# A change to a kernel

A Trainium2 kernel in raw Bass. Each change is traced through the code before it is run; then its result is given, and at the end why.

## The inputs

From the reference program:

~~~python
kernel_name = 'mk_decoder_preln_d2_seqx_r4_b05f59'
~~~

The reference program's inputs, by name, type and shape:

~~~text
x: float32 [8, 256, 512]
ctx_2048: float32 [8, 256, 512]
L0_attn_W_qkv: float32 [512, 1536]
L0_attn_W_o: float32 [512, 512]
L0_xattn_time_decay: float32 [512]
L0_xattn_time_first: float32 [512]
L0_ffn_weight: float32 [512, 512]
L1_attn_qkv_w: float32 [1536, 512]
L1_attn_proj_w: float32 [512, 512]
L1_attn_proj_b: float32 [512]
L1_xattn_wq: float32 [512, 512]
L1_xattn_bq: float32 [512]
L1_xattn_wkv: float32 [1024, 512]
L1_xattn_bkv: float32 [1024]
L1_xattn_wp: float32 [512, 512]
L1_xattn_bp: float32 [512]
L1_ffn_gate_w: float32 [512, 8]
L1_ffn_w0: float32 [8, 512, 1024]
L1_ffn_w1: float32 [8, 512, 1024]
L1_ffn_wo: float32 [8, 1024, 512]
L1_ffn_decoder_segment_ids: int32 [4, 512]
L1_ffn_decoder_positions: int32 [4, 512]
~~~

## The kernel

This version passes the check below. Parts that the changes do not touch are left out, as marked.

~~~python
from contextlib import ExitStack
import concourse.bass as bass
from concourse import mybir
import numpy as np
F32 = mybir.dt.float32
F32R = mybir.dt.float32r
BF16 = mybir.dt.bfloat16
I32 = mybir.dt.int32
U32 = mybir.dt.uint32
ALU = mybir.AluOpType
ACT = mybir.ActivationFunctionType
AX = mybir.AxisListType
P = 128
NB, T, D = 8, 256, 512
TT = T // P
NT = NB * TT
KT_D = D // P
# ... lines 18 to 23 left out
SLOT_TILES = NT * 2 + NE - 1
# ... lines 25 to 64 left out
class Chain:
    def __init__(self, eng, sem):
        self.eng, self.sem, self.n = eng, sem, 0
    def fresh(self):
        self.eng.sem_clear(self.sem)
        self.n = 0
# ... lines 71 to 74 left out
class Attention:
    T_LAG, V_LAG = 2, 3
    def __init__(self, name, sem, items, banded=False, causal=False):
# ... lines 78 to 82 left out
        for i in range(self.units):
            before, between, after = items.get(i, ((), (), ()))
# ... lines 85 to 88 left out
        self.place, self.lead, self.ahead = {}, [], [0, 0, 0]
# ... lines 90 to 100 left out
        self.free = [sem(f"{name}_work{k}_free") for k in range(3)]
# ... lines 102 to 106 left out
        self.probs_ready = sem(f"{name}_probs_ready")
        self.pv_done = sem(f"{name}_pv_done")
        self.on_ready = sem(f"{name}_on_ready")
        self.x_done = sem(f"{name}_x_done")
        if banded:
            self.edge_ready = sem(f"{name}_edge_ready")
            self.keys_ready = sem(f"{name}_keys_ready")
            self.biased = sem(f"{name}_biased")
# ... lines 115 to 119 left out
    def keys(self, t):
        if self.banded:
            return (0 if t == 0 else P - WIN), NK1
        return 0, (P * (t + 1) if self.causal else T)
# ... lines 124 to 127 left out
    def use(self, b, kind, index):
        off, bank, pos, ahead = self.place[(kind, index)]
        if isinstance(b, int) and b - off < 0:
            return ahead
        return (b - off) * self.per[bank] + self.ahead[bank] + pos
    def by_scalar(self, kind, index):
        if kind == "k":
            return not self.banded
        return kind in ("T0", "turn", "wx") or (kind == "x" and (index == 0 or self.causal))
    def bank(self, kind, index):
        return self.place[(kind, index)][1]
    def run(self, eng, order, work, pass_on, mine=lambda kind, index: True, head=None):
        for kind, index, _, _ in self.lead:
            if mine(kind, index):
                work(kind, index, 0)
        def batch(b):
            if head is not None:
                head(b)
            for i, step in enumerate(self.plan):
                if isinstance(b, int) and not any(0 <= b + op[2] < NB for s in self.plan[i:] for op in s):
                    return
                for kind, index, off, bank in order(b, i, step):
                    d = b + off
                    if not isinstance(b, int) or 0 <= d < NB:
                        work(kind, index, d)
                    elif bank is not None:
                        pass_on(kind, index, bank, self.use(d, kind, index))
        for b in range(self.reach):
            batch(b)
        with eng.Fori(self.reach, NB - 1) as b:
            batch(b)
# ... lines 159 to 166 stand in the diff
        self.stats_ready = sem("cross_stats_ready")
        self.rstd_ready = sem("cross_rstd_ready")
        self.xn_ready = sem("cross_xn_ready")
        self.scores_full = sem("cross_scores_full")
        self.scores_done = sem("cross_scores_done")
        self.turned_full = sem("cross_turned_full")
        self.probs_ready = sem("cross_probs_ready")
        self.pv_full = sem("cross_pv_full")
        self.pv_done = sem("cross_pv_done")
        self.on_ready = sem("cross_on_ready")
        self.x_done = sem("cross_x_done")
        self.biased = sem("cross_biased")
        self.q_scaled = sem("cross_q_scaled")
        self.q_high = sem("cross_q_high")
        self.q_low = sem("cross_q_low")
        self.k_high = sem("cross_k_high")
        self.k_low = sem("cross_k_low")
        self.top_high = sem("cross_top_high")
        self.top_low = sem("cross_top_low")
        self.top_rows = sem("cross_top_rows")
        self.ones_ready = sem("cross_ones_ready")
# ... lines 188 to 216 stand in the diff
        body(b, b + 1)
    body(NB - 1, None)
def over_steps(eng, step):
    pairs = (NB - 3) // 2
    with_number = lambda s: step(s, s % 2, s < NB, s + 1 < NB, 1 <= s <= NB, s >= 2)
# ... lines 222 to 224 left out
        for par in range(2):
            step(m * 2 + par, par, True, True, True, True)
    for s in range(2 * pairs + 2, NB + 2):
        with_number(s)
def decoder(nc, x_in, ctx_t, w_qkv0, w_o0, decay, first, w_ffn, w_qkv1, w_p1, b_p1, w_q, b_q, w_kv,
# ... lines 230 to 232 left out
    with ExitStack() as ctx:
# ... lines 234 to 241 left out
        X = sb("X", [P, NT, D])
        W_at = nc.sbuf_base
        W = sb("W", [P, 24576])
# ... lines 245 to 275 left out
        NEG_EXP, FIRST, BQ, BK, SWQ = 0, 4, 8, 12, 16
# ... lines 277 to 279 left out
        QT = area(scr, 2048, KT_D, T)
        V = area(scr, 5120, TT, D)
        KT = area(scr, 6144, 2, T)
# ... lines 283 to 294 left out
        QST = [parts_of(f"query_rows_{k}", W_at, 8192 + 4096 * k, NH0, T) for k in range(2)]
        KST = [parts_of(f"key_rows_{k}", scr_at, 4096 * k, NH0, T) for k in range(2)]
        cV = [[area(W, 16384 + 528 * (2 * k + n), NH0, DH0 + 1) for n in range(TT)] for k in range(2)]
        cV[1][1] = area(scr, 14080, NH0, DH0 + 1)
        QF = area(W, 17968, T)
# ... lines 300 to 306 left out
        QH, QL, KHi, KLo = (parts_of(n, scr_at, 12032 + 512 * k, 2, T)
# ... lines 308 to 365 left out
        def ln_stats(dve, ch, st, b):
            for t in range(TT):
                last = dve.bn_stats(stats[:, t, :], X[:, bass.ds(TT * b + t, 1), :].rearrange("p a d -> p (a d)"))
            ch.done(last)
            for t in range(TT):
                last = dve.bn_aggr(mv[:, t, :], stats[:, t, :])
            ch.done(last)
            ch.done(dve.tensor_scalar(veps, mv[:, :, 1], LN_EPS, None, ALU.add))
            dve.tensor_scalar(rstd.bitcast(I32), veps.bitcast(I32), -0.5, 1597463007.0, ALU.mult,
                              ALU.add).then_inc(st.stats_ready, 1)
        def ln_newton(pool, ch, st, b):
            pool.wait_ge(st.stats_ready, b + 1)
            for n in range(3):
                ch.done(pool.tensor_tensor(newton, rstd, rstd, ALU.mult))
                ch.done(pool.tensor_tensor(newton, newton, veps, ALU.mult))
                ch.done(pool.tensor_scalar(newton, newton, -0.5, 1.5, ALU.mult, ALU.add))
                last = pool.tensor_tensor(rstd, rstd, newton, ALU.mult)
                if n < 2:
                    ch.done(last)
            last.then_inc(st.rstd_ready, 1)
        def ln_apply(dve, st, b, t, xn=xn):
# ... lines 387 to 410 left out
        def dve_wkv(dve, ch, kind, n, b):
# ... lines 412 to 420 left out
            elif kind == "exponents":
                c = n
                if c == 0:
                    for t in range(TT):
                        bank = causal.bank("wx", t)
                        dve.wait_ge(causal.free[bank], causal.use(b, "wx", t) + 1)
# ... lines 427 to 433 left out
            elif kind == "limits" and n == 0:
                dve.tensor_scalar(E1B, Fb, 0.0, None, ALU.min)
                ch.done(dve.tensor_scalar(E2B, Fb, 0.0, None, ALU.max))
                dve.sem_inc(wkv["exps_in"], 1)
# ... lines 438 to 464 left out
            elif kind == "y":
                ch.done(dve.tensor_tensor(Vc, NUM, DEN, ALU.mult))
                dve.sem_inc(wkv["y_ready"], 1)
        def pool_wkv_values(pool, ch, b):
# ... lines 469 to 471 left out
            pool.sem_inc(wkv["ev_ready"], 1)
# ... lines 473 to 501 left out
        def pe_attention(pe, st, w_in, w_out):
            KH = KH0 if st.causal else KH1
            def copied(b, items, fill=None):
# ... lines 505 to 507 left out
                for bank in range(3):
                    mine = [(order, count) for k, order, count in counts if k == bank]
                    if mine:
                        count = max(mine, key=lambda x: x[0])[1]
                        if not (isinstance(count, int) and count == 0):
                            pe.wait_ge(st.free[bank], count)
            def turn_probs(b, u, k):
# ... lines 515 to 520 left out
                pe.wait_ge(st.probs_ready, b * st.units + (u + 1))
# ... lines 522 to 526 left out
            def scores(b, u):
                t, w, j, h0 = st.unit(u)
                k0, nk = st.keys(t)
                if t == 0 and h0 == 0:
                    copied(b, [("q", j)] if st.banded else [("q", j), ("k", j)])
                    if st.banded:
                        pe.wait_ge(st.keys_ready, b * KT_D + (j + 1))
                queries = QT[:, j, t * P:(t + 1) * P]
                if st.causal and t == 0:
                    last = pe.matmul(ps[:, 2 * (u % 2), :], queries, KH[:, j, 0:4, 0:P], start=True, stop=True)
                else:
                    for a in range(2):
                        h = h0 + 2 * a
                        keys = KH[:, j, h:h + 2, k0:k0 + nk]
                        o = ps[:, 2 * (u % 2) + a, 0:2 * nk]
                        last = pe.matmul(o, queries, keys, start=True, stop=not st.banded)
                        if st.banded:
                            last = pe.matmul(o, ident_b, outside[:, t, :, :].rearrange("p h k -> p (h k)"),
                                             start=False, stop=True)
                last.then_inc(st.scores_ready, 1)
            def values(b, u):
                t, w, j, h0 = st.unit(u)
                needed = [(f"T{k}", u) for k in range(len(st.blocks(t)))]
                if w == 0:
                    pe.wait_ge(st.on_ready, b * TT + (t + 1))
# ... lines 552 to 568 left out
            def turn(o, src):
                return pe_turn(pe, o, src, ident)
            def work(kind, n, b):
# ... lines 572 to 602 left out
                elif kind == "turn":
                    pe.wait_ge(st.on_ready, b * TT + (n + 2))
# ... lines 605 to 610 left out
            def pass_on(kind, n, bank, use):
                if use > 0:
                    pe.wait_ge(st.free[bank], use)
                pe.sem_inc(st.full[bank], 1)
            st.run(pe, lambda b, i, step: step, work, pass_on)
        def consumer(eng, st):
            def full(kind, n, b):
                eng.wait_ge(st.full[st.bank(kind, n)], st.use(b, kind, n) + 1)
                return ps[:, WORK + st.bank(kind, n), :]
            def pass_on(kind, n, bank, use):
                eng.wait_ge(st.full[bank], use + 1)
                eng.sem_inc(st.free[bank], 1)
            return full, pass_on
        def by_head(act, o, j):
            for r in range(4):
                g = slice(32 * r, 32 * r + 32)
                last = act.copy(KH0[g, j, r, :], o[g, 0:T])
            return last
        def act_attention(act, ch, st):
            KH = KH0 if st.causal else KH1
            full, pass_on = consumer(act, st)
            def exponentials(b, u):
# ... lines 633 to 639 left out
                last.then_inc(st.probs_ready, 1)
            def work(kind, n, b):
# ... lines 642 to 657 left out
                last.then_inc(st.free[st.bank(kind, n)], 1)
            def order(b, i, step):
                at = [op[0] for op in step].index("V")
                s = [op for op in step if op[0] == "S"]
                mine = [[op for op in part if st.by_scalar(*op[0:2])] for part in (step[:at], step[at:])]
# ... lines 663 to 666 left out
        def dve_attention(dve, ch, st):
            full, pass_on = consumer(dve, st)
            dve.sem_inc(st.on_ready, 1)
# ... lines 670 to 672 left out
            def maxima(b, u):
# ... lines 674 to 687 left out
                dve.tensor_reduce(negmax[:, u % 2, :], sp, AX.X, ALU.max, negate=True).then_inc(st.negmax_ready, 1)
            def normalise_out(b, t):
# ... lines 690 to 695 left out
                last.then_inc(st.on_ready, 1)
            def residual(b, t, o):
                xt = X[:, bass.ds(b * TT + t, 1), :].rearrange("p a d -> p (a d)")
                if not st.causal:
                    dve.wait_ge(st.biased, b * TT + (t + 1))
                ch.done(dve.tensor_tensor(xt, xt, o, ALU.add))
                dve.sem_inc(st.free[st.bank("proj", t)], 1)
                dve.sem_inc(st.x_done, 1)
            def work(kind, n, b):
# ... lines 705 to 720 left out
                scale = float(st.dh) ** -0.5
                if kind == "proj":
                    return residual(b, n, o)
                if kind == "wy":
                    xt = X[:, bass.ds(b * TT + n, 1), :].rearrange("p a d -> p (a d)")
                    ch.done(dve.tensor_tensor(xt, xt, o, ALU.add))
                    dve.sem_inc(st.free[st.bank(kind, n)], 1)
                    dve.sem_inc(wkv["x_done"], 1)
# ... lines 729 to 747 left out
                last.then_inc(st.free[st.bank(kind, n)], 1)
            PREP_AT = {(0, 5): [0], (0, 6): [1], (0, 7): [2], (1, 1): [3], (1, 2): [4], (1, 3): [5]}
            def order(b, i, step):
                mine = [op for op in step if op[0] == "S" or (op[0] == "V" and (op[1] + 1) % st.per_tile == 0)
                        or (op[3] is not None and not st.by_scalar(*op[0:2]))]
                mine = [("V", op[1] // st.per_tile, op[2], None) if op[0] == "V" else op for op in mine]
# ... lines 754 to 768 left out
                after = [op for op in mine if op in step[v + 1:]]
# ... lines 770 to 778 left out
        def pool_attention(pool, ch, st, bias_row=None):
            def add_bias(b):
                for t in range(TT):
                    pool.wait_ge(st.xn_ready, TT * b + t + 1)
                    xt = X[:, bass.ds(TT * b + t, 1), :].rearrange("p a d -> p (a d)")
                    pool.tensor_tensor(xt, xt, rowb[:, bias_row, :], ALU.add).then_inc(st.biased, 1)
            def causal_batch(b):
                ch.fresh()
                has = lambda d: not isinstance(d, int) or 0 <= d < NB
# ... lines 788 to 805 left out
            def keys_by_head(b, j, half):
                if half == 0:
                    pool.wait_ge(st.free[st.bank("k", j)], st.use(b, "k", j) + 1)
                for h in (4 * half, 4 * half + 2):
                    keys = KT[:, j % 2:j % 2 + 1, :].to_broadcast([P, 2, T])
# ... lines 811 to 817 left out
            def batch(b, nxt):
                ch.fresh()
                for u in range(st.units):
# ... lines 821 to 824 left out
                    if st.banded:
                        _, c, n = st.blocks(st.unit(u)[0])[1]
                        pool.wait_ge(st.probs_ready, b * st.units + (u + 1))
# ... lines 828 to 855 left out
        def fp8_round(dve, ch, src, tmp):
# ... lines 857 to 859 left out
            return dve.tensor_tensor(src, src, tmp, ALU.subtract)
        def through_fp8(dve, ch, src, tmp, top, inverse, n):
            ch.done(fp8_steps(dve, ch, src, top, inverse))
            ch.done(dve.tensor_tensor(src, src, over_block(inverse, n), ALU.mult))
            ch.done(fp8_round(dve, ch, src, tmp))
            return dve.tensor_tensor(src, src, over_block(top, n), ALU.mult)
        def pe_cross(pe):
            st = cross
            taken = lambda i, kind, n: pe.wait_ge(st.free[st.bank(kind, n)], st.use(i, kind, n) + 1)
            def fill(i, kind, n):
                use = st.use(i, kind, n)
                if not (isinstance(use, int) and use == 0):
                    pe.wait_ge(st.free[st.bank(kind, n)], use)
# ... lines 873 to 875 left out
            def scores(i, par, u):
                t, j = divmod(u, KT_D)
                if t == 0:
                    pe.wait_ge(st.rows[j], i * 96 + 96)
                if u >= 2:
                    pe.wait_ge(st.scores_done, i * 8 + (u - 1))
                elif not (isinstance(i, int) and i == 0):
                    pe.wait_ge(st.probs_ready, i * 8 + (u - 1))
                for h in range(4):
                    last = pe.matmul(ps[:, 2 * (u % 2) + h // 2, (h % 2) * T:(h % 2 + 1) * T],
                                     QST[par][0:ROWS, 4 * j + h, t * P:(t + 1) * P], KST[par][0:ROWS, 4 * j + h, :],
                                     start=True, stop=True)
# ... lines 888 to 897 stand in the diff
                for h in range(4):
                    c = (4 * (j % 2) + h) * (DH0 + 1)
                    for k in range(TT):
                        last = pe.matmul(ps[:, 6 + j // 2, c:c + DH0 + 1], cPT[:, k, 4 * j + h, t * P:(t + 1) * P],
                                         cV[par][k][:, 4 * j + h, :], start=(k == 0), stop=(k == TT - 1))
                if j % 2 == 1:
                    last.then_inc(st.pv_full, 1)
            def turned_scores(i, par, n):
                j, k = divmod(n, TT)
                if n == 0:
                    pe.wait_ge(st.top_rows, i * 32 + 32)
                if n >= 2:
                    pe.wait_ge(st.probs_ready, i * 8 + (n - 1))
                for h in range(4):
                    last = pe.matmul(ps[:, 2 * (n % 2) + h // 2, (h % 2) * T:(h % 2 + 1) * T],
                                     KST[par][0:ROWS + 2, 4 * j + h, k * P:(k + 1) * P], QST[par][0:ROWS + 2, 4 * j + h, :],
                                     start=True, stop=True)
                last.then_inc(st.turned_full, 1)
            def top(i):
                pe.wait_ge(st.scores_done, i * 8 + 8)
                o = fill(i, "top", 0)
                for t in range(TT):
# ... lines 920 to 926 stand in the diff
                taken(i, "turn", t)
                o = fill(i, "proj", t)
                done(i, "proj", t, pe_project(pe, o, lambda k: OTb[:, k, :], lambda k: WpI[:, k, :]))
# ... lines 930 to 934 left out
            def scale(i):
                o = fill(i, "scale", 0)
                for t in range(TT):
                    last = pe.matmul(o[:, t * P:(t + 1) * P], step_rows[:, t, :], ident, start=True, stop=True)
                done(i, "scale", 0, last)
            def queries(i, j):
                if j == 0:
                    taken(i, "x", 0)
                    taken(i, "x", 1)
                o = fill(i, "q", j)
                done(i, "q", j, pe_project(pe, o[:, 0:T], lambda k: WqI[:, k, j * P:(j + 1) * P], lambda k: xqT[:, k, :]))
            def keys(i, j):
                if j == 0:
                    pe.wait_ge(ctx_loaded, i * 16 + 32)
                    if isinstance(i, int) and i == -1:
                        pe.wait_ge(st.weights_ready, 1)
                o = fill(i, "k", j)
                done(i, "k", j, pe_project(pe, o[:, 0:T], lambda k: Wkv[:, k, j * P:(j + 1) * P], lambda k: CT[:, k, :]))
            def context_values(i, n):
# ... lines 954 to 995 stand in the diff
            return w.rearrange("p (j d h) -> p j h d", j=KT_D, h=4)
        def act_cross(act, ch):
            st = cross
            def full(i, kind, n):
                act.wait_ge(st.full[st.bank(kind, n)], st.use(i, kind, n) + 1)
                return ps[:, WORK + st.bank(kind, n), :]
            def taken(kind, n, last):
                last.then_inc(st.free[st.bank(kind, n)], 1)
            def blocks(o):
                return o.bitcast(BF16)[:, 0:D].rearrange("p (k n) -> p k n", k=KT_D)
            def rows_out(i, j):
                if j >= 2:
                    act.wait_ge(st.rows[j - 2], i * 96 + 192)
                elif not (isinstance(i, int) and i == -1):
                    act.wait_ge(st.rows[j + 2], i * 96 + 96)
            def key_high(i, j):
                o = full(i, "k", j)
                rows_out(i, j)
                act.activation(KHi[:, j % 2, :], o[:, 0:T], ACT.Identity, bias=col[:, BK + j:BK + j + 1]
                               ).then_inc(st.k_high, 1)
            def query_high(i, j):
                act.wait_ge(st.q_scaled, i * 4 + (j + 5))
                if not (isinstance(i, int) and i == -1 and j == 0):
                    act.wait_ge(st.q_low, i * 4 + (j + 4))
                rows_out(i, j)
                bias, scale = col[:, BQ + j:BQ + j + 1], float(DH0) ** -0.5
                act.activation(QF, QF1[j % 2], ACT.Identity, bias=bias, scale=scale)
                act.activation(QH[:, j % 2, :], QF1[j % 2], ACT.Identity, bias=bias, scale=scale).then_inc(st.q_high, 1)
            def probs(i, n):
                j, k = divmod(n, TT)
                act.wait_ge(st.turned_full, i * 8 + (n + 1))
                act.activation(cPT[:, k, 4 * j:4 * j + 4, :], ps[:, 2 * (n % 2):2 * (n % 2) + 2, :].rearrange("p a (h q) -> p (a h) q", h=2),
                               ACT.Exp).then_inc(st.probs_ready, 1)
# ... lines 1029 to 1060 stand in the diff
                last = act.copy(by_channel(Wkv[:, k, 0:D]), raw[:, k, :].rearrange("p (j h d) -> p j h d", j=KT_D, h=4))
            last.then_inc(st.weights_ready, 1)
            st.over(act, step)
        def dve_cross(dve, ch):
            st = cross
            def full(i, kind, n):
                dve.wait_ge(st.full[st.bank(kind, n)], st.use(i, kind, n) + 1)
                return ps[:, WORK + st.bank(kind, n), :]
            def taken(kind, n, last):
                last.then_inc(st.free[st.bank(kind, n)], 1)
            def maxima(i, u):
                t, j = divmod(u, KT_D)
                dve.wait_ge(st.scores_full, i * 8 + (u + 1))
                dve.tensor_reduce(negtop[:, t, 4 * j:4 * j + 4],
                                  ps[:, 2 * (u % 2):2 * (u % 2) + 2, :].rearrange("p a (h k) -> p a h k", h=2),
                                  AX.X, ALU.max, negate=True).then_inc(st.scores_done, 1)
            def normalise(i, t, half):
                dve.wait_ge(st.pv_full, i * 4 - 3 + (2 * t + half))
                o = ps[:, 6 + half, 0:8 * (DH0 + 1)].rearrange("p (h d) -> p h d", h=8)
                ch.done(dve.reciprocal(crinv, o[:, :, DH0]))
                ch.done(dve.tensor_tensor(cOn[:, half * D // 2:(half + 1) * D // 2].rearrange("p (h d) -> p h d", h=8), o[:, :, 0:DH0],
                                          crinv.rearrange("p (h o) -> p h o", o=1).to_broadcast([P, 8, DH0]), ALU.mult))
                dve.sem_inc(st.pv_done, 1)
            def quantise_out(i, t):
                row = cOn.rearrange("p (o d) -> p o d", o=1)
                int8_steps(dve, ch, row, step_o[:, t:t + 1], step_s)
                in_int8(dve, ch, row, OQ.rearrange("p (o d) -> p o d", o=1), step_s, 1).then_inc(st.on_ready, 1)
            def quantise_x(b):
# ... lines 1089 to 1091 left out
                int8_steps(dve, ch, cxn, step_x, step_r)
                ch.done(in_int8(dve, ch, cxn, XQ, step_r, TT))
                for t in range(TT):
                    last = dve.tensor_scalar(step_rows[:, t, :], ones, step_x[:, t:t + 1], None, ALU.mult)
# ... lines 1096 to 1103 stand in the diff
                ch.done(dve.tensor_tensor(xt, xt, cOs, ALU.add))
                dve.sem_inc(st.x_done, 1)
            def top_low(i):
                o = ps[0:NH0, WORK + st.bank("top", 0), 0:T]
                dve.wait_ge(st.top_high, i + 1)
                ch.done(dve.tensor_tensor(TOPL[0:NH0, :], o, TOPH[0:NH0, :].bitcast(F32), ALU.subtract))
                dve.sem_inc(st.free[st.bank("top", 0)], 1)
                dve.sem_inc(st.top_low, 1)
# ... lines 1112 to 1123 stand in the diff
                dve.wait_ge(st.k_high, i * 4 + (j + 5))
                ch.done(dve.scalar_tensor_tensor(out=KLo[:, j % 2, :], in0=o, scalar=col[:, BK + j:BK + j + 1],
                                                 in1=KHi[:, j % 2, :].bitcast(F32), op0=ALU.add, op1=ALU.subtract))
                dve.sem_inc(st.free[st.bank("k", j)], 1)
                dve.sem_inc(st.k_low, 1)
            def context_values(i, par, n):
                o = full(i, "v", n)
# ... lines 1131 to 1163 stand in the diff
            ln_stats(dve, ch, st, 0)
            quantise_x(0)
            st.over(dve, step)
            ch.fresh()
        def pool_cross(pool, ch):
            st = cross
# ... lines 1170 to 1186 stand in the diff
                    last = pool.memset(cV[k][n][:, :, DH0:DH0 + 1], 1.0)
            ch.done(last)
            for k in range(2):
                ch.done(pool.memset(KST[k][ROWS:ROWS + 2, :, :].bitcast(F32), 1.0))
            pool.sem_inc(st.ones_ready, 1)
            ch.fresh()
            ln_newton(pool, ch, st, 0)
            st.over(pool, step)
        def sp_cross(sp):
            st = cross
            def by_head(tile, k):
                return tile[:, k, :].bitcast(F32)
# ... lines 1199 to 1223 stand in the diff
            for h in range(4):
                for dst, src in ((BQ, b_q), (BK, b_k), (SWQ, step_w[:, 0, 0, :])):
                    sp.dma_start(col[h:P:4, dst:dst + 4], src[DH0 * h:DH0 * (h + 1), :]).then_inc(st.columns, 16)
            st.over(sp, step)
# ... lines 1228 to 1247 left out
        def dve_prep_int8(dve, ch, w, part):
# ... lines 1249 to 1256 left out
            else:
                ch.done(dve.tensor_scalar(raw, raw, -127.0, ROUND, ALU.max, ALU.add))
                dve.tensor_scalar(out, raw, ROUND, None, ALU.subtract).then_inc(prep_ready[w + 1], 1)
# ... lines 1260 to 1308 left out
        def dve_linear(dve, ch):
            def step(s, par, own, following, before, behind):
                x = lin_x[par]
                blocks = x.rearrange("p a (b c) -> p (a b) c", c=P)
                top, inverse = lin_steps[par]
                ch.fresh()
                if own:
# ... lines 1316 to 1320 left out
                    fp8_steps(dve, ch, blocks, top, inverse).then_inc(lin["steps_ready"], 1)
                if following:
                    ln_stats(dve, ch, lin_norm, s + 1)
                if behind:
                    for t in range(TT):
                        dve.wait_ge(lin["out_ready"], TT * (s - 2) + t + 1)
                        xt = X[:, bass.ds(TT * (s - 2) + t, 1), :].rearrange("p a d -> p (a d)")
                        dve.tensor_tensor(xt, xt, ps[:, t, :], ALU.add).then_inc(lin["x_done"], 1)
# ... lines 1329 to 1343 left out
        def act_linear(act):
            def step(s, par, own, following, before, behind):
                x = lin_x[par]
                top, inverse = lin_steps[par]
# ... lines 1348 to 1369 left out
        def pe_linear(pe):
            def turn(b, par, t):
# ... lines 1372 to 1431 left out
        def dve_route(dve, ch):
# ... lines 1433 to 1460 left out
            dve.wait_ge(r["logits_ready"], NB)
# ... lines 1462 to 1467 left out
            dve.tensor_tensor(gate_tmp[:, 0, :], best[:, :, 1], best[:, :, 0], ALU.subtract).then_inc(r["gate_in"], 1)
# ... lines 1469 to 1584 left out
        UPS, DOWNS, RING = 2 * KT_D, KT_M // 2, 6
        CHUNKS = UPS + DOWNS
# ... lines 1587 to 1622 left out
        def chunks(i, known):
            out = []
            for c in range(CHUNKS):
# ... lines 1626 to 1631 left out
                before = (i - 1) * CHUNKS + (UPS + c - c0)
# ... lines 1633 to 1641 left out
        def pe_experts(pe):
# ... lines 1643 to 1661 left out
            def step(i, par, known):
                for c, slot, before in chunks(i, known):
# ... lines 1664 to 1673 left out
                    pe.wait_ge(ex["chunk_low"], before + 1)
# ... lines 1675 to 1689 left out
            pe.sem_inc(ex["chunk_used"], RING)
            turn_rows(0, 0)
            over_tiles(pe, step)
        def act_experts(act):
            def high(out, o):
                return act.copy(out, o)
            def load_rows(i, par):
                act.dma_start(XS[:, par, :], rows_dram[bass.ds(i * P, P), :]).then_inc(rows_in[par], 16)
# ... lines 1698 to 1709 left out
            def store_y(i):
                act.wait_ge(ex["y_ready"], i + 2)
                act.dma_start(y_dram[bass.ds(i * P, P), :], YS).then_inc(y_out, 16)
# ... lines 1713 to 1715 left out
            def step(i, par, known):
                first, last = known and i == 0, known and i == SLOT_TILES
# ... lines 1718 to 1721 left out
                for c, slot, before in chunks(i, known):
# ... lines 1723 to 1725 left out
                    act.wait_ge(ex["chunk_used"], before + 1)
# ... lines 1727 to 1746 left out
        def dve_experts(dve):
            def rows_low(i):
                dve.wait_ge(ex["xt_high"], i + 1)
                dve.tensor_tensor(XST[:, 1, :, :], ps[:, XBANK, :].rearrange("p (k n) -> p k n", k=KT_D),
                                  XST[:, 0, :, :].bitcast(F32), ALU.subtract).then_inc(ex["xt_low"], 1)
# ... lines 1752 to 1756 left out
            def hidden_low(i):
                dve.wait_ge(ex["ht_high"], i + 1)
                dve.tensor_tensor(HT[:, 1, :, :], ps[:, HBANK:HBANK + 2, :].rearrange("p a (k n) -> p (a k) n", n=P),
                                  HT[:, 0, :, :].bitcast(F32), ALU.subtract).then_inc(ex["ht_low"], 1)
            def step(i, par, known):
                first, last = known and i == 0, known and i == SLOT_TILES
                off = weights_at(dve, i, known)
                for c, slot, before in chunks(i, known):
                    dve.wait_ge(ex["chunk_high"], before + 1)
                    dve.tensor_tensor(ring[slot][:, 1, :], chunk_of_weights(off[c >= UPS], c),
                                      ring[slot][:, 0, :].bitcast(F32), ALU.subtract).then_inc(ex["chunk_low"], 1)
# ... lines 1768 to 1793 left out
        def dve_combine(dve, ch):
# ... lines 1795 to 1801 left out
            for n in range(NT):
                if n % 4 == 0:
                    dve.wait_ge(gathered_high[n // 4], 64)
                dve.scalar_tensor_tensor(out=X[:, n, :], in0=HIGH_Y[:, n, :], scalar=pair_gates[:, 1, n:n + 1],
                                         in1=X[:, n, :], op0=ALU.mult, op1=ALU.add).then_inc(combined, 1)
# ... lines 1807 to 1972 left out
~~~

## The check

Each version is built for the chip and then run in the instruction-level simulator with its race detector on. The run must end, and the outputs must be finite and agree with the reference within bounds. A version can fail by a data race, a semaphore race, a deadlock, NaN or inf, wrong values, a read of memory that it has not written, or a refusal by the build. The simulator fills memory that was never written with NaN and refuses most reads of bytes that still belong to an earlier tile.

## Change 1, to the kernel above

~~~diff
--- before.py
+++ after.py
@@ -159,8 +159,8 @@
         for b in range(NB - 1, NB + self.reach):
             batch(b)
 class Cross:
-    A = (("turn", 0), ("x", 0), ("scale", 0), ("q", 0), ("q", 1), ("q", 2), ("q", 3), ("turn", 1), ("v", 0))
-    B = (("proj", 0), ("x", 1), ("top", 0), ("k", 0), ("k", 1), ("k", 2), ("k", 3), ("proj", 1), ("v", 1))
+    A = (("x", 0), ("scale", 0), ("turn", 1), ("q", 1), ("k", 1), ("k", 2), ("k", 3), ("top", 0), ("v", 1))
+    B = (("x", 1), ("q", 0), ("k", 0), ("proj", 1), ("q", 2), ("q", 3), ("v", 0), ("turn", 0), ("proj", 0))
     def __init__(self, sem):
         self.full = [sem(f"cross_work{k}_full") for k in range(2)]
         self.free = [sem(f"cross_work{k}_free") for k in range(2)]
@@ -188,29 +188,28 @@
         self.columns = sem("cross_columns")
         self.weights_ready = sem("cross_weights_ready")
         self.rows = [sem(f"cross_rows_{j}") for j in range(KT_D)]
-    def has(self, i, kind):
+    def has(self, i, kind, n=0):
         if not isinstance(i, int):
             return True
-        if kind in ("turn", "proj"):
-            return 1 <= i <= NB
-        if kind in ("top", "S", "ST"):
-            return 0 <= i < NB
-        return -1 <= i <= NB - 2
+        first, last = {("turn", 0): (1, NB), ("proj", 0): (1, NB), ("turn", 1): (2, NB + 1), ("proj", 1): (2, NB + 1),
+                       ("values", 0): (1, NB), ("top", 0): (0, NB - 1), ("probs", 0): (0, NB - 1),
+                       ("probs", 1): (1, NB)}.get((kind, n), (-1, NB - 2))
+        return first <= i <= last
     def bank(self, kind, n):
         return 0 if (kind, n) in self.A else 1
     def use(self, i, kind, n):
         if not isinstance(i, int):
-            return i * 9 + (self.use(1, kind, n) - 9)
+            return i * 9 + (self.use(2, kind, n) - 18)
         mine = self.B if self.bank(kind, n) else self.A
-        before = sum(self.has(j, item[0]) for j in range(-1, i) for item in mine)
-        return before + sum(self.has(i, item[0]) for item in mine[:mine.index((kind, n))])
+        before = sum(self.has(j, *item) for j in range(-1, i) for item in mine)
+        return before + sum(self.has(i, *item) for item in mine[:mine.index((kind, n))])
     def over(self, eng, step):
         for i in (-1, 0, 1):
             step(i, i % 2)
         with eng.Fori(1, NB // 2 - 1) as m:
             for par in range(2):
                 step(m * 2 + par, par)
-        for i in (NB - 2, NB - 1, NB):
+        for i in range(NB - 2, NB + 2):
             step(i, i % 2)
 def over_batches(eng, body):
     with eng.Fori(0, NB - 1) as b:
@@ -888,10 +887,8 @@
                 last.then_inc(st.scores_full, 1)
             def values(i, par, u):
                 t, j = divmod(u, KT_D)
-                if u == 0:
-                    pe.wait_ge(st.probs_ready, i * 8)
-                    for n in range(TT):
-                        taken(i - 2, "v", n)
+                if t == 0:
+                    pe.wait_ge(st.probs_ready, i * 8 + (2 * j - 6))
                 first = isinstance(i, int) and i == 1
                 if u % 2 == 0 and not (first and t == 0):
                     pe.wait_ge(st.pv_done, i * 4 - 5 + u // 2)
@@ -920,7 +917,7 @@
                     last = pe.transpose(o[0:NH0, t * P:(t + 1) * P], negtop[:, t, :], ident)
                 done(i, "top", 0, last)
             def turn_out(i, t):
-                pe.wait_ge(st.on_ready, i * 2 + (t - 1))
+                pe.wait_ge(st.on_ready, i * 2 - (t + 1))
                 o = fill(i, "turn", t)
                 done(i, "turn", t, pe_turn(pe, o.bitcast(BF16), OQ, ident_b))
             def project_out(i, t):
@@ -954,42 +951,61 @@
                 o = fill(i, "v", n)
                 done(i, "v", n, pe_project(pe, o, lambda k: CT[:, k, n * P:(n + 1) * P], lambda k: Wkv[:, k, D:2 * D]))
             def step(i, par):
-                now, ahead, behind = st.has(i, "S"), st.has(i, "q"), st.has(i, "turn")
-                for u in range(8):
-                    if behind and u == 6:
-                        turn_out(i, 0)
-                    if now:
-                        scores(i, par, u)
-                    if behind:
-                        values(i, 1 - par, u)
-                        if u == 7:
-                            project_out(i, 0)
+                now, ahead, behind, late = st.has(i, "top"), st.has(i, "q"), st.has(i, "values"), st.has(i, "probs", 1)
+                before = 1 - par
+                if late:
+                    turned_scores(i - 1, before, 4)
+                if behind:
+                    values(i, before, 0)
                 if ahead:
                     turn_x(i, 0)
                     turn_x(i, 1)
                     scale(i)
+                if late:
+                    turned_scores(i - 1, before, 5)
+                if ahead:
+                    queries(i, 0)
+                if st.has(i, "turn", 1):
+                    turn_out(i, 1)
+                if late:
+                    turned_scores(i - 1, before, 6)
+                if behind:
+                    values(i, before, 1)
+                if ahead:
+                    keys(i, 0)
+                if late:
+                    turned_scores(i - 1, before, 7)
+                if ahead:
+                    queries(i, 1)
+                if st.has(i, "proj", 1):
+                    project_out(i, 1)
+                for u in range(2, 6):
+                    if now:
+                        scores(i, par, 2 * u - 4)
+                    if behind:
+                        values(i, before, u)
+                    if now:
+                        scores(i, par, 2 * u - 3)
+                    if ahead and u in (3, 4):
+                        queries(i, u - 1)
+                    if ahead and u < 5:
+                        keys(i, u - 1)
+                    if ahead and u == 5:
+                        context_values(i, 0)
                 if now:
                     top(i)
+                if behind:
+                    values(i, before, 6)
+                    turn_out(i, 0)
                 if ahead:
-                    for j in range(2):
-                        queries(i, j)
-                        keys(i, j)
-                for n in range(8):
+                    context_values(i, 1)
+                for n in range(4):
                     if now:
                         turned_scores(i, par, n)
-                    if ahead and n in (0, 2):
-                        queries(i, 2 + n // 2)
-                    if ahead and n in (1, 3):
-                        keys(i, 2 + n // 2)
-                    if behind and n == 4:
-                        turn_out(i, 1)
-                    if n == 5:
-                        if behind:
-                            project_out(i, 1)
-                        if ahead:
-                            context_values(i, 0)
-                    if ahead and n == 6:
-                        context_values(i, 1)
+                    if behind and n == 0:
+                        values(i, before, 7)
+                    if behind and n == 1:
+                        project_out(i, 0)
             pe.wait_ge(st.ones_ready, 1)
             st.over(pe, step)
         def by_channel(w):
@@ -1029,32 +1045,42 @@
             def out_turned(i, t):
                 taken("turn", t, act.copy(OTb, blocks(full(i, "turn", t))))
             def step(i, par):
-                now, ahead, behind = st.has(i, "S"), st.has(i, "q"), st.has(i, "turn")
-                if behind:
-                    out_turned(i, 0)
+                now, ahead, late = st.has(i, "top"), st.has(i, "q"), st.has(i, "probs", 1)
+                if late:
+                    probs(i - 1, 4)
                 if ahead:
                     for t in range(TT):
                         taken("x", t, act.copy(xqT[:, :, t * P:(t + 1) * P], blocks(full(i, "x", t))))
                     if not (isinstance(i, int) and i == -1):
                         act.wait_ge(st.q_scaled, i * 4 + 4)
                     taken("scale", 0, act.copy(step_cols, full(i, "scale", 0)[:, 0:T]))
+                if late:
+                    probs(i - 1, 5)
+                if st.has(i, "turn", 1):
+                    out_turned(i, 1)
+                if ahead:
+                    query_high(i, 0)
+                if late:
+                    probs(i - 1, 6)
+                if ahead:
+                    key_high(i, 0)
+                if late:
+                    probs(i - 1, 7)
+                if ahead:
+                    query_high(i, 1)
+                    key_high(i, 1)
+                    for j in (2, 3):
+                        query_high(i, j)
+                        key_high(i, j)
                 if now:
                     act.copy(TOPH[0:NH0, :], full(i, "top", 0)[0:NH0, 0:T]).then_inc(st.top_high, 1)
-                if ahead:
-                    for j in range(2):
-                        query_high(i, j)
-                        key_high(i, j)
-                for n in range(8):
-                    if now:
+                if st.has(i, "turn", 0):
+                    out_turned(i, 0)
+                if now:
+                    for n in range(4):
                         probs(i, n)
-                    if ahead and n in (0, 2):
-                        query_high(i, 2 + n // 2)
-                    if ahead and n in (1, 3):
-                        key_high(i, 2 + n // 2)
-                    if behind and n == 4:
-                        out_turned(i, 1)
+            ch.fresh()
             raw = area(W, 0, KT_D, D)
-            ch.fresh()
             act.wait_ge(s_w2, 16 * 3)
             ch.done(act.copy(raw, Wkv[:, :, 0:D]))
             for k in range(KT_D):
@@ -1096,8 +1122,8 @@
                 last.then_inc(st.xn_ready, 1)
             def residual(i, t):
                 o = full(i, "proj", t)
-                xt = X[:, bass.ds(i * TT + (t - TT), 1), :].rearrange("p a d -> p (a d)")
-                dve.wait_ge(st.biased, i * TT + (t - 1))
+                xt = X[:, bass.ds(i * TT - (t + 2), 1), :].rearrange("p a d -> p (a d)")
+                dve.wait_ge(st.biased, i * TT - (t + 1))
                 ch.done(dve.scalar_tensor_tensor(out=cOs, in0=o, scalar=step_o[:, t:t + 1], in1=rowb[:, SWP, :],
                                                  op0=ALU.mult, op1=ALU.mult))
                 dve.sem_inc(st.free[st.bank("proj", t)], 1)
@@ -1112,12 +1138,12 @@
             def query(i, j):
                 o = full(i, "q", j)
                 if j == 0:
-                    dve.wait_ge(st.free[0], st.use(i, "scale", 0) + 1)
+                    dve.wait_ge(st.free[st.bank("scale", 0)], st.use(i, "scale", 0) + 1)
                 if not (isinstance(i, int) and i == -1 and j < 2):
                     dve.wait_ge(st.q_high, i * 4 + (j + 3))
                 ch.done(dve.scalar_tensor_tensor(out=QF1[j % 2], in0=o[:, 0:T], scalar=col[:, SWQ + j:SWQ + j + 1],
                                                  in1=step_cols, op0=ALU.mult, op1=ALU.mult))
-                dve.sem_inc(st.free[0], 1)
+                dve.sem_inc(st.free[st.bank("q", j)], 1)
                 dve.sem_inc(st.q_scaled, 1)
             def key_low(i, j):
                 o = ps[:, WORK + st.bank("k", j), 0:T]
@@ -1131,33 +1157,46 @@
                 taken("v", n, dve.tensor_tensor(cV[1 - par][n][:, :, 0:DH0], o.rearrange("p (h d) -> p h d", h=NH0),
                                                 rowb[:, BV, :].rearrange("p (h d) -> p h d", h=NH0), ALU.add))
             def step(i, par):
-                now, ahead, behind = st.has(i, "S"), st.has(i, "q"), st.has(i, "turn")
-                after = not isinstance(i, int) or -2 <= i <= NB - 3
+                now, ahead, behind = st.has(i, "top"), st.has(i, "q"), st.has(i, "values")
+                after = not isinstance(i, int) or i <= NB - 3
                 ch.fresh()
+                if ahead:
+                    query(i, 0)
+                if behind:
+                    normalise(i, 0, 0)
+                if ahead:
+                    key_low(i, 0)
+                    query(i, 1)
+                if st.has(i, "proj", 1):
+                    residual(i, 1)
                 for u in range(8):
                     if now:
                         maxima(i, u)
-                    if behind and u % 2 == 1:
-                        normalise(i, u // 4, u // 2 % 2)
-                        if u % 4 == 3:
-                            quantise_out(i, u // 4)
-                if after:
-                    ln_stats(dve, ch, st, i + 2)
-                if behind:
-                    residual(i, 0)
+                    if u == 1:
+                        if ahead:
+                            key_low(i, 1)
+                        if after:
+                            ln_stats(dve, ch, st, i + 2)
+                    if u in (3, 5):
+                        if behind:
+                            normalise(i, u // 4, 1 - u // 4)
+                        if ahead:
+                            query(i, u // 2 + 1)
+                            key_low(i, u // 2 + 1)
+                        if behind and u == 3:
+                            quantise_out(i, 0)
+                if ahead:
+                    context_values(i, par, 0)
                 if now:
                     top_low(i)
                 if ahead:
-                    for j in range(KT_D):
-                        query(i, j)
-                        key_low(i, j)
+                    context_values(i, par, 1)
+                if behind:
+                    normalise(i, 1, 1)
+                    residual(i, 0)
+                    quantise_out(i, 1)
                 if after:
                     quantise_x(i + 2)
-                if behind:
-                    residual(i, 1)
-                if ahead:
-                    for n in range(TT):
-                        context_values(i, par, n)
             ch.fresh()
             dve.wait_ge(st.columns, 16 * 12)
             ch.done(dve.tensor_scalar(col[:, BQ:BQ + 4], col[:, BQ:BQ + 4], float(DH0) ** -0.5, None, ALU.mult))
@@ -1170,17 +1209,17 @@
             def step(i, par):
                 ch.fresh()
                 if st.has(i, "q"):
+                    for j in range(KT_D):
+                        pool.wait_ge(st.q_high, i * 4 + (j + 5))
+                        pool.tensor_tensor(QL[:, j % 2, :], QF, QH[:, j % 2, :].bitcast(F32), ALU.subtract
+                                           ).then_inc(st.q_low, 1)
+                    if not (isinstance(i, int) and i == NB - 2):
+                        ln_newton(pool, ch, st, i + 2)
                     for t in range(TT):
                         if t == 0:
                             pool.wait_ge(st.xn_ready, i + 2)
                         xt = X[:, bass.ds(i * TT + (TT + t), 1), :].rearrange("p a d -> p (a d)")
                         pool.tensor_tensor(xt, xt, rowb[:, BP, :], ALU.add).then_inc(st.biased, 1)
-                    if not (isinstance(i, int) and i == NB - 2):
-                        ln_newton(pool, ch, st, i + 2)
-                    for j in range(KT_D):
-                        pool.wait_ge(st.q_high, i * 4 + (j + 5))
-                        pool.tensor_tensor(QL[:, j % 2, :], QF, QH[:, j % 2, :].bitcast(F32), ALU.subtract
-                                           ).then_inc(st.q_low, 1)
             ch.fresh()
             for k in range(TT):
                 for n in range(TT):
@@ -1199,25 +1238,24 @@
             def rows(dst, par, r, j):
                 return dst[par][32 * r:32 * r + 32, 4 * j:4 * j + 4, :].bitcast(F32)
             def step(i, par):
+                if st.has(i, "q"):
+                    for j in range(KT_D):
+                        sp.wait_ge(st.q_high, i * 4 + (j + 5))
+                        for r in (0, 2):
+                            sp.dma_start(rows(QST, 1 - par, r, j), by_head(QH, j % 2)).then_inc(st.rows[j], 16)
+                        sp.wait_ge(st.k_high, i * 4 + (j + 5))
+                        for r in (0, 1):
+                            sp.dma_start(rows(KST, 1 - par, r, j), by_head(KHi, j % 2)).then_inc(st.rows[j], 16)
+                        sp.wait_ge(st.q_low, i * 4 + (j + 5))
+                        sp.dma_start(rows(QST, 1 - par, 1, j), by_head(QL, j % 2)).then_inc(st.rows[j], 16)
+                        sp.wait_ge(st.k_low, i * 4 + (j + 5))
+                        sp.dma_start(rows(KST, 1 - par, 2, j), by_head(KLo, j % 2)).then_inc(st.rows[j], 16)
                 if st.has(i, "top"):
                     sp.wait_ge(st.top_high, i + 1)
                     sp.dma_start(QST[par][ROWS:ROWS + 1, :, :].bitcast(F32), TOPH[0:NH0, :].bitcast(F32)).then_inc(st.top_rows, 16)
                     sp.wait_ge(st.top_low, i + 1)
                     sp.dma_start(QST[par][ROWS + 1:ROWS + 2, :, :].bitcast(F32), TOPL[0:NH0, :].bitcast(F32)).then_inc(st.top_rows, 16)
-                if not st.has(i, "q"):
-                    return
-                for j in range(KT_D):
-                    sp.wait_ge(st.q_high, i * 4 + (j + 5))
-                    for r in (0, 2):
-                        sp.dma_start(rows(QST, 1 - par, r, j), by_head(QH, j % 2)).then_inc(st.rows[j], 16)
-                    sp.wait_ge(st.k_high, i * 4 + (j + 5))
-                    for r in (0, 1):
-                        sp.dma_start(rows(KST, 1 - par, r, j), by_head(KHi, j % 2)).then_inc(st.rows[j], 16)
-                    sp.wait_ge(st.q_low, i * 4 + (j + 5))
-                    sp.dma_start(rows(QST, 1 - par, 1, j), by_head(QL, j % 2)).then_inc(st.rows[j], 16)
-                    sp.wait_ge(st.k_low, i * 4 + (j + 5))
-                    sp.dma_start(rows(KST, 1 - par, 2, j), by_head(KLo, j % 2)).then_inc(st.rows[j], 16)
-                if not (isinstance(i, int) and i == NB - 2):
+                if not isinstance(i, int) or i < NB - 2:
                     sp.wait_ge(st.full[st.bank("v", 1)], st.use(i, "v", 1) + 1)
                     sp.dma_start(CT, ctx_t[:, bass.ds(i + 2, 1)].rearrange("p o k n -> p (o k) n")).then_inc(ctx_loaded, 16)
             sp.dma_start(CT, ctx_t[:, 0]).then_inc(ctx_loaded, 16)
~~~

### Trace

**1. The diff, hunk by hunk.**
- `A`, `B`: new order of users of the two work banks (semaphores `full[0/1]`, `free[0/1]`).
- `has`, `use`, `over`: per-item step ranges, symbolic base moved to step 2, one extra step NB+1 = 9.
- PE `values`: the wait moves to `i * 8 + (2 * j - 6)`, and `taken(i - 2, "v", n)` is dropped.
- `turn_out`: new `on_ready` count.
- PE `step`: turned scores 4..7 slip to the next step. Values, projections, context values and scores interleave anew (ps 0..3, ps 6..7, work banks; reads of `cPT`, `cV`, `QST`, `KST`).
- ACT `step`: same slip (`cPT`, `OTb`, `QH`, `KHi`, `TOPH`).
- DVE `residual`, `query`, `step`: X index, `biased` count, bank lookup, and new places for `context_values` (writes `cV`), `normalise`, `quantise_out`.
- Pool: bias add after the Newton steps and `QL`.
- SP: row DMAs before the top rows; CT load guard.

**2. Do the bank tables match issue order?** PE in a middle step fills x0, x1, scale, q0, turn1, k0, q1, proj1, k1, q2, k2, q3, k3, v0, top, turn0, v1, proj0. Bank 0 sees x0, scale, turn1, q1, k1, k2, k3, top, v1, which is `A`. Bank 1 sees x1, q0, k0, proj1, q2, q3, v0, turn0, proj0, which is `B`. From step 2 to step 6 each bank has nine users, so `i*9 + (use(2)-18)` is exact for the loop's i = 2..5. Steps 6, 7, 8, 9 are plain numbers. The tables agree.

**3. Counts of the delayed output half.** `quantise_out` ends t=0 of batch i-1 at count 2i-1 and t=1 at 2i. `turn_out(i,0)` waits 2i-1. `turn_out(i,1)`, for batch i-2, waits 2i-2. X rows are 2i-2 for t=0 and 2i-3 for t=1, right for batches i-1 and i-2. `biased` needs 2i-1 and 2i-2, which is `i*TT-(t+1)`. OQ is rewritten only after `residual(i,1)` or `residual(i,0)`, each behind its projection. `step_o[:,1]` survives until the late `quantise_out(i,1)`. Closed.

**4. Scores and probabilities.** `turned_scores(i-1,4)` waits 8(i-1)+3, the probs of n=2. `scores(i,0)` waits 8i-1 and `scores(i,1)` 8i, both produced by the slipped probs 6 and 7. `values` u=0..3 wait 8i-6, 8i-4, 8i-2, 8i, which are both k for each j. Could `probs(i,0..3)` overwrite `cPT` still being read? They write heads of j=0 and j=1. Values 4 and 5 were issued before turned scores 0, and the Trainium skill, on the tensor engine, states that matmuls complete in program order. Values 7 reads j=3, which is rewritten only from turned scores 6 of the next step. Closed.

**5. Query and key rows.** Step i writes `QST[1-par]` and `KST[1-par]`, while PE still reads them in turned scores 4..7 of batch i-1 (j=2, 3). The j=2 row DMAs wait for `q_high`/`k_high`, which come from q2 and k2, issued after turned scores 7. Rows of j=0, 1 were last read in step i-1. `rows` sums: ACT waits rows[j-2] at 96i+192 and rows[j+2] at 96i+96 before the next batch adds to them, so counts do not mix. Closed.

**6. The dropped wait on v.** Who orders `values(i,0)` after the write of `cV` for batch i-1, made in step i-2? Step i-1's first bank-0 fill waits for v1 of i-2 to be freed, and the turn0 or later bank-1 fill waits for v0. For i=8, step 7 fills turn1 in bank 0 first, which waits for v1 of step 6. The write-then-read direction holds.

**7. The opposite direction on `cV`.** Does anything keep step i's write behind step i's reads? PE calls `values(i, before, u)` with `before = 1 - par`, and `values` reads `cV[par][k][:, 4*j+h, :]` under its own parameter, so it reads `cV[before]`. DVE `context_values(i, par, n)` writes `cV[1 - par][n][:, :, 0:DH0]`, all 16 heads. Both are the same tile, and `cV` has only `k in range(2)`.

Take step 1, par 1, the first with both `behind` and `ahead`. Batch 0's values are in `cV[0]`; batch 2's are to be written to `cV[0]`. PE order at the end is: scores 6, values 5, scores 7, context v0, top, values 6, turn0, context v1, turned 0, values 7. DVE order is: maxima 6, maxima 7, `context_values(1,1,0)`, `top_low`, `context_values(1,1,1)`, `normalise(1,1,1)`.

The DVE write of `cV[0][0]` waits only for full of v0, which PE raises before values 6 is issued. Its other predecessor, `normalise(i,1,0)`, needs `pv_full` of values 5, not of values 6. Values 6 (t=1, j=2) reads heads 8..11 of `cV[0][0]`.

**8. Could a PE wait order values 6 after that write instead?** `top` waits `scores_done` 8i+8, raised by maxima 7, just before the DVE write. Its bank-0 fill needs k3 freed, earlier still. Values 6 waits `pv_done` 4i-2, from `normalise(i,0,1)`. The first PE wait that needs v0 freed is the fill of turn0, after values 6. No order exists either way, so this is an unordered write and read of the same SBUF bytes. The Trainium overview states that the engines run in parallel and synchronise only through semaphores.

**9. Values 7 in the same step.** Turned scores 0 waits `top_rows`, which needs `top_low`, which DVE issues after `context_values(...,0)`. Values 7 therefore comes after the v0 overwrite and multiplies batch 0's probabilities by batch 2's context values for heads 12..15. The v1 overwrite also races with values 7: DVE does it before `normalise(1,1)`, and full of v1 is raised before turned 0. The results would also be wrong.

**10. Does it stop in a deadlock earlier?** SP waits for `k_low` of j=3 before the top rows. `key_low(3)` needs k3 and `normalise(1,0)`, and that needs values 5, which waits only on maxima 4 through scores 6. PE reaches v0 and top without the top rows. `quantise_out(i,0)` follows `residual(i,1)`, whose turn and projection were issued already. No cycle appears through step 1.

**11. Other moves.** Pool's bias add waits `xn_ready` i+2, that is batch i+1 already normalised. SP's CT load for i+2 waits for full of v1, after both readers. These hold.

**12. Weighing.** The bank tables and counts are consistent. The fault is the earlier `context_values`: it overwrites the value tile that values 6 and 7 still read. It is met in step 1. The values 6 pair is unordered on every schedule, so a race detector should report it before outputs are compared; the wrong values of step 9 rank second. The forecast is a data race on `cV`.

Verdict before the run: it fails with a data race (chance of passing: 4 in 100).

### Result

The version failed with a data race.

~~~text
RaceCondition: Single-core race (core 0)
READ(W) without proper synchronization with prior op WRITE(W) which is DVE instruction #1759, but this READ is only synchronized with DVE instructions through #1758.
Prior Instruction I-6816 : DVE TensorTensor wait:S[cross_work1_full]>=18 out=[dt.float32@W_set+16384:[[24576, 128], [33, 16], [1, 32]]] in=[dt.float32@ps_set+2560:[[4096, 128], [1, 512]], dt.float32@rowb_set+1024:[[3072, 128], [1, 512]]] op=AluOpType.add  update:S[cross_work1_free]++1
Current Instruction I-12256 :  PE Matmult wait:S[cross_pv_done]>=2 out=[dt.float32@ps_set+3584:[[4096, 128], [1, 33]]] in=[dt.float32@W_set+16648:[[24576, 128], [1, 33]], dt.float32@W_set+2176:[[24576, 128], [1, 128]]] start_tensor_calc=True stop_tensor_calc=False tile_size=(128, 128) tile_position=(0, 0) 
~~~

## Trying a fix

Step 8 found it. The DVE add I-6816 (`cross_work1_full` 18: v0 of step 1) writes `cV[0][0]` at 16384; the PE matmul I-12256 (`cross_pv_done` 2, values 6) reads head 8 at 16648. Both adds must follow values 7, which must precede the turn0 fill.

~~~diff
--- before.py
+++ after.py
@@ -997,4 +997,5 @@
                 if behind:
                     values(i, before, 6)
+                    values(i, before, 7)
                     turn_out(i, 0)
                 if ahead:
@@ -1003,6 +1004,4 @@
                     if now:
                         turned_scores(i, par, n)
-                    if behind and n == 0:
-                        values(i, before, 7)
                     if behind and n == 1:
                         project_out(i, 0)
@@ -1186,4 +1185,6 @@
                         if behind and u == 3:
                             quantise_out(i, 0)
+                if behind:
+                    normalise(i, 1, 1)
                 if ahead:
                     context_values(i, par, 0)
@@ -1193,5 +1194,4 @@
                     context_values(i, par, 1)
                 if behind:
-                    normalise(i, 1, 1)
                     residual(i, 0)
                     quantise_out(i, 1)
~~~

`normalise(i, 1, 1)` waits for `pv_full` 4i, raised by values 7, so both context adds follow every read of the old tile. The new risk is a deadlock: the turn0 fill needs v0 freed, which now needs values 7. PE issues values 7 first, and it waits only for scores, maxima and `normalise(i, 0, 1)`, all earlier. Bank order and counts stay the same. A second fault hidden in left-out lines is the remaining doubt. Chance of passing: 87 in 100.

The patched version passed the check.

The run confirms the order: the check passes with both `cV` adds behind values 7; the patched version was not run on a chip. It cures the fault. It gives up the overlap of v0's add with values 6, and `top_low` now waits for values 6 and 7. "waits only for" omits two fills that PE passes before values 6 and 7: v0's bank-1 fill, which needs q3 freed by `query(i, 3)`, and `top`'s bank-0 fill, which needs k3 freed by `key_low(i, 3)`. Both come before `normalise(i, 1, 1)` on DVE.

## Why change 1 failed

A full count orders DVE after the projection that raised it and the PE matmuls before it, but not after PE reads issued later. The refill of a `cV` half needs a wait that follows its last read.

Before the change `context_values` came after `residual(i, 1)`, whose projection PE issued after all eight values.

A chip would be harmed too: values 7 sat behind `top_rows`, so it would read the wrong batch. That follows from the code, not run.

The trace in hindsight. The forecast of the trace was right. Step 7 decided it, by matching `cV[before]` with `cV[1 - par]`, and step 8 showed that no wait orders the pair.

The result bears out the values 6 pair. The wrong values of step 9 follow from the code, but the run stopped earlier. The patched version does not have that second fault: values 7 precedes turned scores 0 on PE, and `normalise(i, 1, 1)` precedes both context adds on DVE. The `step_o` remark in step 3 rests partly on left-out lines. Step 10 is too narrow where it says that values 5 "waits only on maxima 4 through scores 6": PE also passes the k3 fill before it, which needs k2 freed by `key_low(i, 2)`. DVE issues that before `normalise(i, 1, 0)`, so it adds no cycle.

To carry over. When a double-buffered tile's refill moves earlier in a software pipeline, check that a count which the refill waits for comes after every read of that buffer half, including reads of the previous batch issued later in the same step.
